# A change to a kernel

A Trainium2 kernel in raw Bass for eight cores. Each change is traced through the code before it is run; then its result is given, and at the end why.

## The inputs

From the reference program:

~~~python
kernel_name = 'mk_recurrent_d2_jaxref_r8_80c78b'
~~~

The reference program's inputs, by name, type and shape, before any split over the cores:

~~~text
L0_attn_x: float32 [1, 1024, 256]
L0_attn_Wq: float32 [256, 256]
L0_attn_bq: float32 [256]
L0_attn_Wk: float32 [256, 256]
L0_attn_bk: float32 [256]
L0_attn_Wv: float32 [256, 256]
L0_attn_bv: float32 [256]
L0_attn_Wo: float32 [256, 256]
L0_attn_bo: float32 [256]
L0_ffn_wq_gate: int32 [704, 256]
L0_ffn_s_gate: float32 [704]
L0_ffn_wq_up: int32 [704, 256]
L0_ffn_s_up: float32 [704]
L0_ffn_wq_down: int32 [256, 704]
L0_ffn_s_down: float32 [256]
L1_attn_Wq: float32 [256, 2048]
L1_attn_Wk: float32 [256, 512]
L1_attn_Wv: float32 [256, 512]
L1_attn_Wo: float32 [2048, 256]
L1_ffn_Wr: float32 [8, 256]
L1_ffn_Wg: float32 [8, 176, 256]
L1_ffn_Wu: float32 [8, 176, 256]
L1_ffn_Wd: float32 [8, 256, 176]
L1_ffn_Wsg: float32 [352, 256]
L1_ffn_Wsu: float32 [352, 256]
L1_ffn_Wsd: float32 [256, 352]
~~~

## The kernel

This version passes the check below. Parts that the changes do not touch are left out, as marked.

~~~python
from contextlib import ExitStack
from itertools import zip_longest
import numpy as np
import concourse.bass as bass
from concourse import mybir
F32, F32R = mybir.dt.float32, mybir.dt.float32r
F16, BF16, I32 = mybir.dt.float16, mybir.dt.bfloat16, mybir.dt.int32
ALU = mybir.AluOpType
ACT = mybir.ActivationFunctionType
AX = mybir.AxisListType
CORES = 8
P = 128
T = 1024
D = 256
NT = T // P
NK = D // P
HALF = 512
NC = T // HALF
EPS = 1e-5
MASKED = -3.0e38
H0, DH0 = 16, 16
SCALE0 = DH0 ** -0.5
# ... lines 23 to 29 left out
TOPK = 2
ZERO_POINT = 128.0
ROWS = T // CORES
ROWS_T = ROWS // NT
QB = 4
class Scope:
    def __init__(self, nc, tag=""):
        self.nc, self.tag, self.stack = nc, tag, ExitStack()
    def __enter__(self):
        self.stack.__enter__()
        return self
    def __exit__(self, *a):
        return self.stack.__exit__(*a)
    def sb(self, name, shape, dt):
        return self.stack.enter_context(self.nc.sbuf_tensor(self.tag + name, shape, dt))
    def ps(self, name, shape, dt=F32):
        return self.stack.enter_context(self.nc.psum_tensor(self.tag + name, shape, dt))
    def sem(self, name):
        return self.stack.enter_context(self.nc.semaphore(self.tag + name))
def f32(ap):
    return ap.bitcast(F32)
def three_pass(pe, out, terms, start=True, stop=True, check=True):
    n, last = 0, None
    for a_hi, a_lo, b_hi, b_lo in terms:
        for a, b in ((a_hi, b_hi), (a_hi, b_lo), (a_lo, b_hi)):
            last = pe.matmul(out, a, b, start=start and n == 0,
                             stop=stop and n == 3 * len(terms) - 1, skip_group_check=not check)
            n += 1
    return last
def project_values(pe, out, t, xn_hi, xn_lo, wv):
    cut = slice(t * P, t * P + P)
    three_pass(pe, out, [(xn_hi[:, k, cut], xn_lo[:, k, cut], wv["wv_hi"][:, k, :], wv["wv_lo"][:, k, :])
                         for k in range(NK)], stop=False)
    pe.matmul(out, wv["ident_r"][:, :], wv["bv_hi"][:, :], start=False, stop=False)
    return pe.matmul(out, wv["ident_r"][:, :], wv["bv_lo"][:, :], start=False, stop=True)
def norm_project0(nc, w, x0, xn_tok, xn_hi, xn_lo, ident, zero, qz, kz, vz, wv, v_raw):
    QK = 2 * H0 * DH0
    PAIR = 2
    PAIRS = NT // PAIR
    PROJ = 4
    LAG = PROJ - 1
    PER_BANK = NT // PROJ
    BY_DVE = 1
    with Scope(nc) as s:
# ... lines 74 to 98 left out
        def pairs(z):
            return z.rearrange("p h r d -> p (h r d)").rearrange("p (a c) -> p a c", c=P)
        def rotated(t, a, n):
            return rot[:, t % 2, a * D:a * D + D].rearrange("p (h d) -> p h d", h=H0)\
                .unsqueeze(2).broadcast_to([P, H0, n, DH0])
        def rows_to(b, t):
            at = slice(4 * (b % 2), 4 * (b % 2) + 4)
            return qz[:, t * P // HALF, at, t * P % HALF:t * P % HALF + P] if b < 2 else kz[:, at, tok(t)]
        def halves(t, a):
            z = (zq, zk)[a][:, t % 2]
            return (z[:, :, 0:2, :], z[:, :, 2:3, :]) if a == 0 else (z[:, :, 0:3:2, :], z[:, :, 1:2, :])
        with nc.Block() as block:
            @block.sync
            def _(sp):
                for sem, group in w["loads"]:
                    for out, src in group:
                        sp.dma_start(out, src).then_inc(sem, 16)
                for sem, group in w["loads"]:
                    sp.wait_ge(sem, 16 * len(group))
            @block.tensor
            def _(pe):
                def norm_transposed(b):
                    for t in range(PAIR * b, PAIR * b + PAIR):
                        pe.wait_ge(norm_done, t + 1)
                        for k in range(NK):
                            at = k * PAIR * P + t % PAIR * P
                            last = pe.transpose(tp[b][:, at:at + P], xn_tok[:, t, k * P:k * P + P], ident[:, :])
                    last.then_inc(xT_ready, 1)
                def project(t):
                    if t == 0:
                        pe.wait_ge(w_lo_done["pool"], 1)
                        pe.wait_ge(w_lo_done["dve"], 1)
                    if t >= PROJ:
                        pe.wait_ge(qk_done, t - PROJ + 1)
                    pe.wait_ge(lo_done, t // PAIR + 1)
                    three_pass(pe, proj[t % PROJ], [(xn_hi[:, k, tok(t)], xn_lo[:, k, tok(t)],
                                                           w["w0_hi"][:, k, :], w["w0_lo"][:, k, :]) for k in range(NK)])\
                        .then_inc(proj_ready, 1)
                def to_rows(t):
# ... lines 138 to 141 left out
                    for b in range(4):
                        if t == 0:
                            pe.wait_ge(lo_done, b + 1)
                        else:
                            pe.wait_ge(tp_dve if b < BY_DVE else tp_act,
                                       (t - 1) * BY_DVE + b + 1 if b < BY_DVE else (t - 1) * (4 - BY_DVE) + b - BY_DVE + 1)
                        z = pairs((zq if b < 2 else zk)[:, t % 2])
                        for j in range(4):
                            last = pe.transpose(tp[b][:, j * P:j * P + P], f32(z[:, 4 * (b % 2) + j, :]), ident[:, :])
                        last.then_inc(tp_ready, 1)
                def values(b):
                    pe.wait_ge(qk_done, NT - PROJ + b + 1)
                    pe.wait_ge(w_lo_done["pool"], 3)
                    for t in range(PER_BANK * b, PER_BANK * (b + 1)):
                        project_values(pe, proj[b][:, t % PER_BANK * D:t % PER_BANK * D + D], t, xn_hi, xn_lo, wv)
# ... lines 157 to 160 left out
                norm_transposed(PAIRS - 1)
                for t in range(1, NT + LAG):
                    if t < NT:
                        project(t)
                    if t >= LAG:
                        to_rows(t - LAG)
                    if NT - 1 <= t < NT - 1 + PROJ:
                        values(t - NT + 1)
            @block.vector
            def _(dve):
                def small(n):
# ... lines 172 to 175 left out
                    elif n == 1:
                        dve.wait_ge(sd_done, 1)
                        step = dve.reciprocal(y, sd)
                    else:
                        dve.wait_ge(small_done, n)
                        if n == 2:
# ... lines 182 to 184 left out
                        elif n == 4:
                            step = dve.tensor_scalar(y2, z, -0.5, 1.5, ALU.mult, ALU.add)
                        else:
                            step = dve.tensor_tensor(rstd, y, y2, ALU.mult)
                    step.then_inc(small_done, 1)
                def normed(t):
                    dve.wait_ge(small_done, 6)
                    dve.tensor_scalar(xn_tok[:, t, :], x0[:, t, :], mv[:, t, 0:1], ln[:, 5, t:t + 1],
                                      ALU.subtract, ALU.mult).then_inc(norm_done, 1)
                def norm_lo(b):
                    cut = slice(b * PAIR * P, (b + 1) * PAIR * P)
                    dve.wait_ge(hi_done, b + 1)
                    dve.tensor_tensor(xn_lo[:, :, cut], tp[b][:, :].rearrange("p (k c) -> p k c", k=NK),
                                      f32(xn_hi[:, :, cut]), ALU.subtract).then_inc(lo_done, 1)
# ... lines 199 to 206 left out
                for b in range(PAIRS):
# ... lines 208 to 213 left out
                    if b >= 1:
                        norm_lo(b - 1)
                for t in range(NT + LAG):
                    if t == 1:
                        norm_lo(PAIRS - 1)
                    if t < NT:
# ... lines 220 to 230 left out
                        def table(tab, lo):
                            v = tab[:, t, :, lo::2] if lo is not None else tab[:, t, :, :]
                            n = DH0 // 2 if lo is not None else DH0
                            return v.unsqueeze(2).broadcast_to([P, 2, H0, n])
                        dve.tensor_tensor(y1, x, table(w["rope_c"], None), ALU.mult).then_inc(terms_done, 1)
                        dve.tensor_tensor(y2[:, :, :, 0::2], x[:, :, :, 1::2], table(w["rope_s"], 0),
                                          ALU.mult).then_inc(terms_done, 1)
                        dve.tensor_tensor(y2[:, :, :, 1::2], x[:, :, :, 0::2], table(w["rope_s"], 1),
                                          ALU.mult).then_inc(terms_done, 1)
                    if t >= LAG:
                        for b in range(BY_DVE):
                            dve.wait_ge(tp_ready, 4 * (t - LAG) + b + 1)
                            dve.tensor_copy(rows_to(b, t - LAG), tp[b][:, :].rearrange("p (a c) -> p a c", a=4)).then_inc(tp_dve, 1)
            @block.gpsimd
            def _(pool):
# ... lines 246 to 307 left out
def attention0(nc, qz, kz, vz, v_raw, ident, diag_ident, diag_mask, diag_mask_t, att):
    PHASES = ((0, 0), (0, 1), (1, 0), (1, 1), (2, 0), (2, 1), (3, 1), (3, 0))
    HG = 4
    QBLOCKS = HALF // P
    MAX_UNITS = (
# ... lines 313 to 315 left out
    MAX_SLOT = ((24, 7, 16), (0, 16, 11, 24, 7, 20, 28))
    SLOTS = 32
    ROW_SLOTS = SLOTS // QBLOCKS
    EXP_UNITS = (
        (((0, 0, 512),), ((1, 128, 384), (3, 384, 128)), ((2, 256, 256),)),
        tuple(((j, 512, 512),) for j in range(5)) + (((5, 640, 384), (7, 896, 128)), ((6, 768, 256),)))
    NP = len(PHASES)
    COUNT = [HG * len(EXP_UNITS[c]) for _, c in PHASES]
    FIRST = [sum(COUNT[:p]) for p in range(NP)]
    ALL = sum(COUNT)
    units = [(p, u, hh) for p, (_, c) in enumerate(PHASES) for u in range(len(EXP_UNITS[c])) for hh in range(HG)]
    quads = [(p, u) for p, (_, c) in enumerate(PHASES) for u in range(len(EXP_UNITS[c]))]
    LAST_QUAD = [(FIRST[p] + COUNT[p]) // HG - 1 for p in range(NP)]
    LAG = 39
    LAG_PV = LAG + 6
    NB, NV, RING = 7, 4, 3
    pv_step = lambda quad: HG * quad + LAG_PV
    M_STEP = [FIRST[p] + COUNT[p] + 3 for p in range(NP)]
    T_STEP = [pv_step(LAST_QUAD[p]) + 3 for p in range(NP)]
    STEPS = T_STEP[-1] + 1
    width = lambda unit: sum(w for _, _, w in unit)
    ring_jobs = []
    for step in range(STEPS):
        ring_jobs += [("S", step)] if step < ALL else []
        ring_jobs += [("E", step - LAG)] if 0 <= step - LAG < ALL else []
        ring_jobs += [("m", p) for p in range(NP) if M_STEP[p] == step]
        ring_jobs += [("T", p) for p in range(NP) if T_STEP[p] == step]
    ring_index = {job: r for r, job in enumerate(ring_jobs)}
    with Scope(nc) as s:
        prob = s.sb("a0_prob", [P, RING, HG, HALF], F32)
        part = s.sb("a0_part", [P, 2, 2, HG, SLOTS], F32)
        neg = s.sb("a0_neg", [P, 2, HG * QBLOCKS], F32)
        neg_parts = s.sb("a0_neg_parts", [P, 2, 2, 2, HG // 2 * QBLOCKS], F32R)
        m_rows = s.sb("a0_m_rows", [2 * HG * QBLOCKS, 2, P], F32)
        o_sb = s.sb("a0_o_sb", [P, 2, HALF], F32)
        rinv = s.sb("a0_rinv", [P, 2, QBLOCKS, HG], F32)
        V = [v_raw[n // 2][:, n % 2 * HALF:n % 2 * HALF + HALF] for n in range(NV)]
        ring = [s.ps(f"a0_ring{b}", [P, HALF]) for b in range(NB - NV)] + V[::-1]
        O = s.ps("a0_O", [P, HALF])
        part_set, v_out = s.sem("a0_part_set"), s.sem("a0_v_out")
        pieces_ready, max_done, neg_done = s.sem("a0_pieces_ready"), s.sem("a0_max_done"), s.sem("a0_neg_done")
        neg_hi_done, neg_lo_done = s.sem("a0_neg_hi_done"), s.sem("a0_neg_lo_done")
        m_ready, m_done = s.sem("a0_m_ready"), s.sem("a0_m_done")
        m_placed = [s.sem(f"a0_m_placed{n}") for n in range(2)]
        scores_ready, exp_done = s.sem("a0_scores_ready"), s.sem("a0_exp_done")
        pv_done, o_done = s.sem("a0_pv_done"), s.sem("a0_o_done")
        t_ready, rinv_done, att_done = s.sem("a0_t_ready"), s.sem("a0_rinv_done"), s.sem("a0_att_done")
        def bank_of(job):
            return ring[ring_index[job] % NB]
        def by_side(hh):
            return hh % 2 * HG // 2 + hh // 2
        def by_slot(x):
            return x.rearrange("p (h b a) -> p h b a", b=2, a=2)
        def in_order(x):
            return x.rearrange("p (h a b) -> p h b a", a=2, b=2)
        def where(p, hh):
            h = HG * PHASES[p][0] + hh
            return h // 2, slice(64 * (h % 2), 64 * (h % 2) + 64)
        with nc.Block() as block:
            @block.sync
            def _(sp):
                for p, (g, c) in enumerate(PHASES):
                    sp.wait_ge(m_done, p + 1)
                    for side in range(2):
                        row = 64 * side + 3 * DH0
                        sp.dma_start(f32(qz[row:row + 2, c, HG // 2 * g:HG // 2 * (g + 1), :]),
                                     m_rows[HG * QBLOCKS * side:HG * QBLOCKS * (side + 1), p % 2, :])\
                            .then_inc(m_placed[p % 2], 16)
                for n in range(2):
                    sp.wait_ge(m_placed[n], 16 * NP)
            @block.tensor
            def _(pe):
                def bank_free(job):
                    r = ring_index[job]
                    if r >= NB:
                        kind, n = ring_jobs[r - NB]
                        pe.wait_ge({"S": max_done, "E": exp_done, "m": m_done, "T": att_done}[kind], n + 1)
                    elif r >= NB - NV:
                        pe.wait_ge(v_out, r - (NB - NV) + 1)
                    return ring[r % NB]
                def pieces(n):
                    p, u, hh = units[n]
                    pair, rows = where(p, hh)
                    bank, at = bank_free(("S", n)), 0
                    for i, k, w in MAX_UNITS[PHASES[p][1]][u]:
                        diag = (i + 1) * P == k + w
                        last = pe.matmul(bank[:, at:at + w], qz[rows, i // QBLOCKS, pair, i % QBLOCKS * P:i % QBLOCKS * P + P], kz[rows, pair, k:k + w],
                                         start=True, stop=not diag)
                        at += w
                        if diag:
                            yield
                            pe.matmul(bank[:, at - P:at], diag_ident[rows, 0, :], diag_mask[rows, 0, :],
                                      start=False, stop=False)
                            yield
                            last = pe.matmul(bank[:, at - P // 2:at], diag_ident[rows, 1, :],
                                             diag_mask[rows, 1, P // 2:P], start=False, stop=True)
                        if at == width(MAX_UNITS[PHASES[p][1]][u]):
                            last.then_inc(pieces_ready, 1)
                        yield
                def scores(n):
                    p, u, hh = units[n]
                    pair, rows = where(p, hh)
                    if n == FIRST[p]:
                        pe.wait_ge(m_placed[p % 2], 16 * 2 * (p // 2 + 1))
                    bank, at = bank_free(("E", n)), 0
                    for j, q, w in EXP_UNITS[PHASES[p][1]][u]:
                        last = pe.matmul(bank[:, at:at + w], kz[rows, pair, j * P:j * P + P],
                                         qz[rows, q // HALF, pair, q % HALF:q % HALF + w],
                                         start=True, stop=q != j * P)
                        if q == j * P:
                            yield
                            pe.matmul(bank[:, at:at + P // 2], diag_ident[rows, 0, :], diag_mask_t[rows, 0, 0:P // 2],
                                      start=False, stop=False)
                            yield
                            last = pe.matmul(bank[:, at:at + P], diag_ident[rows, 1, :], diag_mask_t[rows, 1, :],
                                             start=False, stop=True)
                        at += w
                        if at == width(EXP_UNITS[PHASES[p][1]][u]):
                            last.then_inc(scores_ready, 1)
                        yield
                def weighted(quad):
                    p, u = quads[quad]
                    g, c = PHASES[p]
                    pe.wait_ge(exp_done, HG * quad + HG)
                    if quad == 0:
                        pe.wait_ge(v_out, NV)
                    if u == 0 and p >= 1:
                        pe.wait_ge(o_done, p)
                    at, unit = 0, EXP_UNITS[c][u]
                    for n, (j, q, w) in enumerate(unit):
                        for hh in range(HG):
                            last = pe.matmul(O[32 * hh:32 * hh + 32, q - c * HALF:q - c * HALF + w], vz[:, j, HG * g + hh, :],
                                             prob[:, quad % RING, hh, at:at + w], start=u == 0,
                                             stop=quad == LAST_QUAD[p] and n == len(unit) - 1)
                        at += w
                    last.then_inc(pv_done, 1)
                def maxima_transposed(p):
                    pe.wait_ge(neg_lo_done, 2 * p + 2)
                    bank = bank_free(("m", p))
                    pe.transpose(bank[0:2 * HG * QBLOCKS, 0:P], f32(neg_parts[:, p % 2, :, :, :]).rearrange("p s n r -> p (s n r)"), ident[:, :]).then_inc(m_ready, 1)
                def heads_transposed(p):
                    pe.wait_ge(o_done, p + 1)
                    bank = bank_free(("T", p))
                    for b in range(QBLOCKS):
                        last = pe.transpose(bank[:, b * P:b * P + P], o_sb[:, p % 2, b * P:b * P + P], ident[:, :])
                    last.then_inc(t_ready, 1)
                for step in range(STEPS):
                    for _ in zip_longest(pieces(step) if step < ALL else (), scores(step - LAG) if 0 <= step - LAG < ALL else ()):
                        pass
                    for p in range(NP):
                        if M_STEP[p] == step:
                            maxima_transposed(p)
                    if step >= LAG_PV and (step - LAG_PV) % HG == 0 and (step - LAG_PV) // HG < len(quads):
                        weighted((step - LAG_PV) // HG)
                    for p in range(NP):
                        if T_STEP[p] == step:
                            heads_transposed(p)
            @block.scalar
            def _(act):
                for b in reversed(range(NV)):
                    act.activation(vz[:, 2 * b:2 * b + 2, :, 0:DH0], V[b].rearrange("p (t h d) -> p t h d", t=2, h=H0),
                                   ACT.Copy).then_inc(v_out, 1)
                for step in range(STEPS):
                    n = step - LAG
                    if 0 <= n < ALL:
                        p, u, hh = units[n]
                        w = width(EXP_UNITS[PHASES[p][1]][u])
                        act.wait_ge(scores_ready, n + 1)
                        if n // HG >= RING:
                            act.wait_ge(pv_done, n // HG - RING + 1)
                        act.activation(prob[:, n // HG % RING, hh, 0:w], bank_of(("E", n))[:, 0:w], ACT.Exp).then_inc(exp_done, 1)
                    for p in range(NP):
                        if M_STEP[p] == step:
                            act.wait_ge(m_ready, p + 1)
                            if p >= 2:
                                act.wait_ge(m_placed[p % 2], 16 * 2 * (p // 2))
                            act.activation(m_rows[:, p % 2, :], bank_of(("m", p))[0:2 * HG * QBLOCKS, 0:P], ACT.Copy)\
                               .then_inc(m_done, 1)
                        if pv_step(LAST_QUAD[p]) + 1 == step:
                            act.wait_ge(pv_done, LAST_QUAD[p] + 1)
                            if p >= 2:
                                act.wait_ge(t_ready, p - 1)
                            act.activation(o_sb[:, p % 2, :], O[:, :], ACT.Copy).then_inc(o_done, 1)
            @block.gpsimd
            def _(pool):
                pool.memset(part[:, :, :, :, :], MASKED).then_inc(part_set, 1)
                def negated(p):
                    side = [by_slot(neg[:, p % 2, HG // 2 * QBLOCKS * n:HG // 2 * QBLOCKS * (n + 1)]) for n in range(2)]
                    hi, lo = ([in_order(neg_parts[:, p % 2, n, part, :]) for n in range(2)] for part in range(2))
                    pool.wait_ge(neg_done, p + 1)
                    if p >= 2:
                        pool.wait_ge(m_ready, p - 1)
                    for n in range(2):
                        pool.tensor_copy(hi[n], side[n]).then_inc(neg_hi_done, 1)
                    for n in range(2):
                        pool.wait_ge(neg_hi_done, 2 * p + n + 1)
                        pool.tensor_tensor(lo[n], side[n], f32(hi[n]), ALU.subtract).then_inc(neg_lo_done, 1)
                for p in range(NP):
                    negated(p)
            @block.vector
            def _(dve):
                dve.wait_ge(part_set, 1)
                for step in range(STEPS):
                    if step < ALL:
                        p, u, hh = units[step]
                        g, c = PHASES[p]
                        w, slot = width(MAX_UNITS[c][u]), MAX_SLOT[c][u]
                        dve.wait_ge(pieces_ready, step + 1)
                        dve.tensor_reduce(part[:, c, g % 2, by_side(hh), slot:slot + w // P],
                                          bank_of(("S", step))[:, 0:w].rearrange("p (b x) -> p b x", x=P), AX.X,
                                          ALU.max).then_inc(max_done, 1)
                    for p, (g, c) in enumerate(PHASES):
                        end = FIRST[p] + COUNT[p]
                        if step == end - 1:
                            dve.wait_ge(max_done, end)
                            if p >= 2:
                                dve.wait_ge(neg_lo_done, 2 * (p - 1))
                            dve.tensor_reduce(neg[:, p % 2, :], part[:, c, g % 2, :, :]
                                              .rearrange("p h (r x) -> p (h r) x", x=ROW_SLOTS), AX.X, ALU.max, negate=True)\
                               .then_inc(neg_done, 1)
                        if T_STEP[p] == step:
                            sums = bank_of(("T", p))[:, :].rearrange("p (b h x) -> p b h x", b=QBLOCKS, h=HG)
                            dve.wait_ge(t_ready, p + 1)
                            dve.reciprocal(rinv[:, p % 2, :, :], sums[:, :, :, DH0]).then_inc(rinv_done, 1)
                            dve.wait_ge(rinv_done, p + 1)
                            dve.tensor_tensor(att[:, QBLOCKS * c:QBLOCKS * (c + 1), HG * DH0 * g:HG * DH0 * (g + 1)]
# ... lines 542 to 544 left out
def out0_project1(nc, att, w0, w1, s_down, sc, x0, s_tok, xn_hi, xn_lo, x_tok, xn_tok, ident, small, kT, v, qT, gate):
    UNITS = NC * FT0
    TH = NT // NC
    TB = HALF // D
    RU = 4
    half = lambda c: slice(c * HALF, c * HALF + HALF)
    tok = lambda t: slice(t * P, t * P + P)
    CH = 2 * F1
    CHUNKS = HID1 // CH
    HG = (FB1 + 3) // 4
    KVW = KV1 * DH1
    HH = DH1 // 2
    H_OPS = lambda c: 2 * min(c, CHUNKS - 1) + (c == CHUNKS)
    tp_jobs = [("K", t) for t in range(NT)] + [("H", n) for n in range(HG)] + [("Q", n) for n in range(KV1)]
    tp_index = {j: n for n, j in enumerate(tp_jobs)}
    with Scope(nc) as s:
# ... lines 561 to 580 left out
        bank = [s.ps(f"m_bank{b}", [P, HALF]) for b in range(8)]
        aT = bank[4:8]
        A, B = bank[4:6], bank[6:8]
        acc = bank[0:4]
        N = bank[0:2]
# ... lines 586 to 598 left out
        pick_done, xo_done = [s.sem(f"b1_pick_{n}") for n in ("hi", "lo")], s.sem("b1_xo_done")
        logits_ready, route, exp_done = s.sem("b1_logits_ready"), s.sem("b1_route"), s.sem("b1_exp_done")
        gate1_ready, up1_ready, silu1_done = s.sem("b1_gate_ready"), s.sem("b1_up_ready"), s.sem("b1_silu_done")
        h1_done, pad_done = s.sem("b1_h_done"), s.sem("b1_pad_done")
# ... lines 603 to 606 left out
        def wait_down(engine, n):
            if n % FT0 == FT0 - 1:
                engine.wait_ge(tile_ready, TH * (n // FT0 + 1))
            else:
                engine.wait_ge(down_done, n + 1 - n // FT0)
        with nc.Block() as block:
            @block.sync
            def _(sp):
                w1["load"](sp)
                sp.wait_ge(y_ready, NT // TB)
                w1["load_last"](sp)
            @block.tensor
            def _(pe):
                def attention_transposed(n):
                    c, k = n // NK, n % NK
                    for i in range(TH):
                        last = pe.transpose(aT[n][:, tok(i)], att[:, TH * c + i, k * P:k * P + P], ident[:, :])
                    last.then_inc(aT_ready, 1)
                def attention_out(b):
                    pe.wait_ge(a_lo_done, NK * (b * TB // TH + 1))
                    for t in range(TB * b, TB * b + TB):
                        last = three_pass(pe, acc_tile(t), [(a_hi[:, k, tok(t)], a_lo[:, k, tok(t)], wo_hi[:, k, :],
                                                             wo_lo[:, k, :]) for k in range(NK)])
                    last.then_inc(y_ready, 1)
# ... lines 631 to 657 left out
                def norm_transposed(t):
                    pe.wait_ge(norm_done, t + 1)
                    if t >= 2:
                        pe.wait_ge(lo_done, t - 1)
                    for k in range(NK):
                        last = pe.transpose(N[t % 2][:, k * P:k * P + P], xn_tok[:, t, k * P:k * P + P], ident[:, :])
                    last.then_inc(xT_ready, 1)
                def key_value(t):
                    if t == 0:
                        pe.wait_ge(w1["kv_split"], w1["kv_split_at"])
                        pe.wait_ge(h_done, UNITS)
                    if t >= 2:
                        pe.wait_ge(terms_done, 3 * (t - 1))
                        pe.wait_ge(v_done, t - 1)
                    pe.wait_ge(lo_done, t + 1)
                    for to, at, ready in ((A[t % 2], 0, k_ready), (B[t % 2], KVW, v_ready)):
                        three_pass(pe, to[:, 0:KVW], [(xn_hi[:, k, tok(t)], xn_lo[:, k, tok(t)],
                                                       w1["wkv_hi"][:, k, at:at + KVW], w1["wkv_lo"][:, k, at:at + KVW])
                                                      for k in range(NK)]).then_inc(ready, 1)
                def to_tp(kind, n):
                    m = tp_index[kind, n]
                    if m >= 2:
                        pe.wait_ge(tp_done, m - 1)
                    else:
                        pe.wait_ge(u_done, NT)
                    if kind == "H":
# ... lines 684 to 687 left out
                        for b in blocks:
                            last = pe.transpose(tp[m % 2][:, (b % 4) * P:(b % 4) * P + P], hh1[:, b * P:b * P + P],
                                                ident[:, :])
                    else:
                        r = n if kind == "K" else NT + n
                        pe.wait_ge(rot_done, r + 1)
                        for h in range(KV1):
# ... lines 695 to 697 left out
                def logits():
                    pe.wait_ge(xo_done, 1)
                    for k in range(NK):
                        last = pe.matmul(N[0][:, 0:E1], xoT[:, k, :], small["wr"][:, k, :], start=k == 0, stop=k == NK - 1)
                    last.then_inc(logits_ready, 1)
                def gate_up1(c):
                    if c >= 2:
                        pe.wait_ge(h1_done, H_OPS(c - 1))
                    else:
                        pe.wait_ge(terms_done, 3 * (NT - 1 + c))
                        pe.wait_ge(v_done, NT - 1 + c)
                    for to, wx, ready in ((A[c % 2], w1["wg"], gate1_ready), (B[c % 2], w1["wu"], up1_ready)):
                        for k in range(NK):
                            last = pe.matmul(to[:, 0:CH], xoT[:, k, :], wx[:, k, c * CH:c * CH + CH], start=k == 0,
                                             stop=k == NK - 1)
                        last.then_inc(ready, 1)
                def queries(n):
                    pe.wait_ge(h1_done, H_OPS(CHUNKS - 1 if n < 2 else CHUNKS))
                    for k in range(NK):
                        last = pe.matmul(q_bank[n][:, :], xoT[:, k, :], w1["wq"][:, k, n * KVW:n * KVW + KVW],
                                         start=k == 0, stop=k == NK - 1)
                    last.then_inc(q_ready, 1)
                def down1(blocks):
                    pe.wait_ge(tp_done, tp_index["H", HG - 1] + 1)
                    pe.wait_ge(route, 2)
                    for b in blocks:
                        last = pe.matmul(N[0][:, 0:D], hT[:, b, :], w1["wd"][:, b, :], start=b == 0, stop=b == FB1 - 1)
                    if b == FB1 - 1:
                        last.then_inc(down1_ready, 1)
# ... lines 727 to 730 left out
                for n in range(UNITS + 1):
                    if n < UNITS:
                        gate_up0(n)
                    else:
                        norm_transposed(0)
                        norm_transposed(1)
# ... lines 737 to 769 left out
            def _(act):
                def split_hi(t):
                    act.wait_ge(w0["loaded"][t], 16)
                    act.activation(w_hi[:, t, :], raw[:, t, :], ACT.Copy, bias=-ZERO_POINT).then_inc(w_hi_done, 1)
                def hidden0(n):
                    t = n % FT0
                    act.wait_ge(gate_ready, n + 1)
                    if n >= 2:
                        act.wait_ge(h_done, n - 1)
                    act.activation(sg[:, n % 2, :], A[n % 2][:, :], ACT.Silu, scale=sc[:, t, 0:1]).then_inc(silu_done, 1)
                    if n + 2 < FT0:
                        split_hi(n + 2)
                    act.wait_ge(h_done, n + 1)
                    if n >= 2:
                        wait_down(act, n - 2)
                    act.activation(h_hi[:, n % 2, :], hh[:, n % 2, :], ACT.Copy).then_inc(h_hi_done, 1)
                def ffn0_out(t):
                    act.wait_ge(u_done, t + 1)
                    act.activation(u[:, t % RU, :], u[:, t % RU, :], ACT.Silu).then_inc(g_done, 1)
                def deviation(c):
                    cut = slice(TH * c, TH * c + TH)
                    act.wait_ge(small_done, 6 * c + 1)
                    act.activation(ln[:, 1, cut], ln[:, 0, cut], ACT.Sqrt).then_inc(sd_done, 1)
                def norm_hi(t):
                    act.wait_ge(xT_ready, t + 1)
                    act.activation(xn_hi[:, :, tok(t)], N[t % 2][:, 0:D].rearrange("p (k c) -> p k c", k=NK), ACT.Copy)\
                       .then_inc(hi_done, 1)
                def values(t):
                    act.wait_ge(v_ready, t + 1)
                    act.activation(v[:, t, :], B[t % 2][:, 0:KVW], ACT.Copy).then_inc(v_done, 1)
                def from_tp(kind, n):
# ... lines 801 to 805 left out
                    elif kind == "Q":
                        act.activation(qT[:, n, :, :, :].rearrange("p a h i -> p h a i"),
                                       tp[m % 2][:, :].rearrange("p (h a i) -> p h a i", h=GH1, a=QB), ACT.Copy)\
                           .then_inc(tp_done, 1)
                    else:
                        full = min(4, FB1 - 4 * n)
                        act.activation(hT[:, 4 * n:4 * n + full, :], blocks[:, 0:full, :], ACT.Copy).then_inc(tp_done, 1)
                def silu1(c):
                    act.wait_ge(gate1_ready, c + 1)
                    if c >= 2:
                        act.wait_ge(h1_done, H_OPS(c - 1))
                    act.activation(sg1[:, c % 2, :], A[c % 2][:, 0:CH], ACT.Silu).then_inc(silu1_done, 1)
# ... lines 818 to 841 left out
                act.wait_ge(route, 2)
                act.activation(e[:, 1, :], e[:, 0, :], ACT.Exp).then_inc(exp_done, 1)
                silu1(0)
                from_tp("K", NT - 2)
# ... lines 846 to 861 left out
            def _(pool):
                w1["split"](pool)
                def gated(t):
                    pool.wait_ge(g_done, t + 1)
                    if t == 0:
                        pool.wait_ge(y_done, NT // TB)
                    pool.tensor_tensor(u[:, t % RU, :], u[:, t % RU, :], s_tok[:, t, :], ALU.mult).then_inc(prod_done, 1)
                def rotate(r):
                    pool.wait_ge(terms_done, 3 * r + 3)
                    if r >= 2:
                        job = ("K", r - 2) if r - 2 < NT else ("Q", r - 2 - NT)
                        pool.wait_ge(tp_ready, tp_index[job] + 1)
                    pool.tensor_tensor(rot[:, r % 2, :], t1[:, r % 2, :], t2[:, r % 2, :], ALU.add).then_inc(rot_done, 1)
# ... lines 875 to 881 left out
            def _(dve):
                def split_lo(t):
                    dve.wait_ge(w_hi_done, t + 1)
                    dve.scalar_tensor_tensor(w_lo[:, t, :], raw[:, t, :], -ZERO_POINT, f32(w_hi[:, t, :]), ALU.add,
                                             ALU.subtract).then_inc(w_lo_done, 1)
# ... lines 887 to 900 left out
                def scaled(t):
                    dve.wait_ge(tile_ready, t // 2 * 2 + 2)
                    if t >= RU:
                        dve.wait_ge(x_done, t - RU + 1)
                    dve.tensor_tensor(u[:, t % RU, :], acc_tile(t), s_down[:, :], ALU.mult).then_inc(u_done, 1)
                def layer0_out(t):
                    dve.wait_ge(prod_done, t + 1)
                    if t == 0:
                        dve.wait_ge(w1["kv_split"], w1["kv_split_at"])
                    dve.tensor_tensor(x_tok[:, t, :], u[:, t % RU, :], x0[:, t, :], ALU.add).then_inc(x_done, 1)
                def norm_stats(t):
                    dve.wait_ge(x_done, t + 1)
                    dve.bn_stats(stats[:, t, :], x_tok[:, t, :]).then_inc(stats_done, 1)
                def norm_aggr(t):
                    dve.wait_ge(stats_done, t + 1)
                    dve.bn_aggr(mv[:, t, :], stats[:, t, :]).then_inc(aggr_done, 1)
                def norm_small(c, n):
# ... lines 918 to 922 left out
                    elif n == 1:
                        dve.wait_ge(sd_done, c + 1)
                        step = dve.reciprocal(y, sd)
                    else:
                        dve.wait_ge(small_done, 6 * c + n)
                        if n == 2:
# ... lines 929 to 931 left out
                        elif n == 4:
                            step = dve.tensor_scalar(y2, z, -0.5, 1.5, ALU.mult, ALU.add)
                        else:
                            step = dve.tensor_tensor(rstd, y, y2, ALU.mult)
                    step.then_inc(small_done, 1)
                def normed(t):
                    dve.wait_ge(small_done, 6 * (t // TH + 1))
                    dve.tensor_scalar(xn_tok[:, t, :], x_tok[:, t, :], mv[:, t, 0:1], ln[:, 5, t:t + 1],
                                      ALU.subtract, ALU.mult).then_inc(norm_done, 1)
                def norm_lo(t):
                    dve.wait_ge(hi_done, t + 1)
                    dve.tensor_tensor(xn_lo[:, :, tok(t)], N[t % 2][:, 0:D].rearrange("p (k c) -> p k c", k=NK),
                                      f32(xn_hi[:, :, tok(t)]), ALU.subtract).then_inc(lo_done, 1)
                def rope(r, x, table, n):
# ... lines 946 to 955 left out
                    elif n == 1:
                        term = dve.tensor_tensor(swapped[:, :, 0:HH], heads[:, :, HH:DH1], wide(sin[:, 0:HH], KV1), ALU.mult)
                    else:
                        term = dve.tensor_tensor(swapped[:, :, HH:DH1], heads[:, :, 0:HH], wide(sin[:, HH:DH1], KV1),
                                                 ALU.mult)
                    term.then_inc(terms_done, 1)
                def rope_k(t, terms=(0, 1, 2)):
                    dve.wait_ge(k_ready, t + 1)
                    for n in terms:
                        rope(t, A[t % 2], w1["rope_k"][:, t, :], n)
                def pick(c, steps):
                    own = slice(c * P // NC, (c + 1) * P // NC)
                    for n in steps:
                        for part, src in enumerate((xn_hi, xn_lo)):
                            cols = f32(src[:, :, :]).rearrange("p k (r c) -> p k r c", c=CORES)[:, :, own, n]
                            if n == 0:
                                dve.wait_ge(lo_done, TH * (c + 1))
                                step = dve.tensor_scalar(xo[part][:, :, own], cols, small["pick"][:, 0:1], None, ALU.mult)
                            else:
                                dve.wait_ge(pick_done[part], CORES * c + n)
                                step = dve.scalar_tensor_tensor(xo[part][:, :, own], cols, small["pick"][:, n:n + 1],
# ... lines 977 to 1039 left out
                def chain(instruction):
                    step[0] += 1
                    instruction.then_inc(route, 1)
                    dve.wait_ge(route, step[0])
# ... lines 1044 to 1046 left out
                chain(dve.tensor_scalar(e[:, 0, :], lt, sm[:, 0:1], None, ALU.subtract))
                dve.wait_ge(exp_done, 1)
                chain(dve.tensor_reduce(sm[:, 0:1], e[:, 1, :], AX.X, ALU.add))
                chain(dve.reciprocal(sm[:, 1:2], sm[:, 0:1]))
# ... lines 1051 to 1056 left out
                chain(dve.tensor_tensor(cmp[:, 2, :], cmp[:, 1, :], small["earlier"][:, :], ALU.mult))
# ... lines 1058 to 1076 left out
def attention1(nc, x_tok, sel, kT, v, qT, gate, ident, ident_bf, mask, wo_dram, out):
    UNITS = KV1 * QB
    KEYS = T // QB
# ... lines 1080 to 1085 left out
    PER = first_chunk[QB] // 2
    RP = 4
    PV_STEP = 2 * QB - 1
    O_STEP, Y_STEP = PV_STEP + QB, PV_STEP + QB + 1
    with Scope(nc) as s:
# ... lines 1091 to 1100 left out
        S = [s.ps(f"a1_S{b}", [P, 2 * HALF]) for b in range(2)]
        X = [s.ps(f"a1_X{b}", [P, HALF]) for b in range(2)]
        O = s.ps("a1_O", [P, HALF])
        Y = s.ps("a1_Y", [P, HALF])
        own_ready, own_done = s.sem("a1_own_ready"), s.sem("a1_own_done")
        wo_loaded, stored = s.sem("a1_wo_loaded"), s.sem("a1_stored")
        scores_ready, max_done, exp_done = s.sem("a1_scores_ready"), s.sem("a1_max_done"), s.sem("a1_exp_done")
# ... lines 1108 to 1110 left out
        def chunk_copies(u, odd):
            for m in range(first_chunk[u], first_chunk[u + 1]):
                if m % 2 == odd:
                    j = 4 * (m - first_chunk[u])
                    n = min(4, blocks(u) - j)
                    yield m, pT[u // QB % 2][:, j:j + n, u % QB, :], X[m % 2][:, 0:n * P].rearrange("p (a c) -> p a c", c=P)
        with nc.Block() as block:
            @block.sync
            def _(sp):
                sp.dma_start(wo[:, :, :], wo_dram).then_inc(wo_loaded, 16)
                sp.wait_ge(end, 2)
                sp.dma_start(out, res[:, :]).then_inc(stored, 16)
                sp.wait_ge(stored, 16)
            @block.tensor
            def _(pe):
                def scores(u):
                    g, a, n = u // QB, u % QB, length(u)
                    if u >= 2:
                        pe.wait_ge(exp_done, u - 1)
                    for at in range(0, n, HALF):
                        to = min(at + HALF, n)
                        pe.matmul(S[u % 2][:, at:to], qT[:, g, a, :, :].rearrange("p h i -> p (h i)"),
                                  kT[:, g, at:to], start=True, stop=to != n)
                    pe.matmul(S[u % 2][:, n - KEYS:n], ident_bf[:, :], mask[:, :], start=False, stop=True)\
                        .then_inc(scores_ready, 1)
                def own_rows(t):
                    pe.matmul(Y[:, 0:D], sel[:, t, :], x_tok[:, t, :], start=t == 0, stop=t == NT - 1)\
                        .then_inc(own_ready, 1)
                def prob_transposed(u, part):
                    pe.wait_ge(norm_done, u + 1)
                    for m in range(first_chunk[u], first_chunk[u + 1])[part:part + 1]:
                        if m >= 2:
                            pe.wait_ge((x_act_done, x_dve_done)[m % 2], m // 2)
                        j = 4 * (m - first_chunk[u])
                        for b in range(j, min(j + 4, blocks(u))):
                            last = pe.transpose(X[m % 2][:, (b - j) * P:(b - j) * P + P],
                                                prob[:, u % RP, b * P:b * P + P], ident[:, :])
                        last.then_inc(x_ready, 1)
                def attend(g, part):
                    pe.wait_ge(x_act_done, PER * (g + 1))
                    pe.wait_ge(x_dve_done, PER * (g + 1))
                    if g:
                        pe.wait_ge(o_done, g)
                    for j in range(NT // QB * part, NT // QB * (part + 1)):
                        a = j // 2
                        last = pe.matmul(O[:, a * P:QB * P], v[:, j, g * DH1:g * DH1 + DH1],
                                         pT[g % 2][:, j, a:QB, :].rearrange("p a c -> p (a c)"),
                                         start=j == 0, stop=j == NT - 1)
                    if part == QB - 1:
                        last.then_inc(o_ready, 1)
                def project_out(h):
                    if h == 0:
                        pe.wait_ge(wo_loaded, 16)
                        pe.wait_ge(own_done, 1)
                    pe.wait_ge(o_done, h // GH1 + 1)
                    last = pe.matmul(Y[:, 0:D], oT[:, h, :], wo[:, h, :], start=h == 0, stop=h == KV1 * GH1 - 1)
                    if h == KV1 * GH1 - 1:
                        last.then_inc(y_ready, 1)
# ... lines 1169 to 1182 left out
            def _(act):
                for step in range(Y_STEP + KV1 * GH1):
                    if 1 <= step < UNITS + 1:
                        u = step - 1
                        n = length(u)
                        act.wait_ge(max_done, u + 1)
                        if u >= RP:
                            act.wait_ge(x_ready, first_chunk[u - RP + 1])
                        act.activation(prob[:, u % RP, 0:n], S[u % 2][:, 0:n], ACT.Exp, bias=neg_max[:, u:u + 1],
                                       accum_out=sums[:, u:u + 1]).then_inc(exp_done, 1)
                    if 4 <= step < UNITS + 4:
                        u = step - 4
# ... lines 1195 to 1209 left out
            def _(dve):
                for step in range(UNITS + 3):
                    if step < UNITS:
                        u = step
                        dve.wait_ge(scores_ready, u + 1)
                        dve.tensor_reduce(neg_max[:, u:u + 1], S[u % 2][:, 0:length(u)], AX.X, ALU.max, negate=True)\
                           .then_inc(max_done, 1)
                    if 1 <= step < UNITS + 1:
                        u = step - 1
                        dve.wait_ge(exp_done, u + 1)
                        dve.reciprocal(rinv[:, u:u + 1], sums[:, u:u + 1]).then_inc(rinv_done, 1)
                        dve.wait_ge(rinv_done, u + 1)
# ... lines 1222 to 1311 left out
            def load_f0(sp):
                for t in range(FT0):
                    sp.dma_start(raw_f0[:, t, :], a["wf0"][:, t, :]).then_inc(f0_loaded[t], 16)
                sp.dma_start(raw_kv, a["wkv1"]).then_inc(kv_loaded, 16)
# ... lines 1316 to 1324 left out
                def load_weight(sp, name):
                    full = wts[name]
                    sp.dma_start(full[(slice(None),) * len(full.shape)], a[name]).then_inc(wts_loaded, 16)
                def load_layer1(sp):
                    load_f0(sp)
                    for name in names:
                        if name != "wq":
                            load_weight(sp, name)
                def load_queries1(sp):
                    load_weight(sp, "wq")
                    sp.wait_ge(wts_loaded, 16 * len(names))
                def split_kv(pool):
                    pool.wait_ge(kv_loaded, 16)
                    for k in range(NK):
                        pool.tensor_tensor(wkv_hi[:, k, :], raw_kv[:, k, :],
                                           zero[:, :].broadcast_to([P, 2 * KV1 * DH1]), ALU.add).then_inc(kv_split, 1)
                        pool.wait_ge(kv_split, 2 * k + 1)
                        pool.tensor_tensor(wkv_lo[:, k, :], raw_kv[:, k, :], f32(wkv_hi[:, k, :]), ALU.subtract)\
                            .then_inc(kv_split, 1)
# ... lines 1344 to 1350 left out
def build_program(shapes):
    nc = bass.Bass("TRN2", target_bir_lowering=False)
    a = {n: nc.dram_tensor(f"in_{n}", shape, dt, kind="ExternalInput").ap() for n, (shape, dt) in shapes.items()}
    a["out"] = nc.dram_tensor("out_x", (ROWS, D), F32, kind="ExternalOutput").ap()
    build(nc, a)
    return nc
# ... lines 1357 to 1360 left out
    def tables(half):
        inv = f(1.0) / f(10000.0) ** (np.arange(half, dtype=f) / f(half))
        ang = (pos[:, None] * inv[None, :]).astype(f)
        return np.cos(ang.astype(np.float64)).astype(f), np.sin(ang.astype(np.float64)).astype(f)
# ... lines 1365 to 1368 left out
        both = np.stack([tab * f(SCALE0), tab], 1)
# ... lines 1370 to 1377 left out
    for core in range(CORES):
# ... lines 1379 to 1388 left out
def _rows(w):
    return np.ascontiguousarray(w.reshape(w.shape[0] // P, P, w.shape[1]).transpose(1, 0, 2))
def _ffn0_tiles(wg, wu, wd):
    def pad(w):
        out = np.zeros((FT0 * P, D), w.dtype)
        out[:w.shape[0]] = w
        return out.reshape(FT0, P, D)
    def up(w):
        return pad(w).reshape(FT0, P, NK, P).transpose(0, 3, 2, 1).reshape(FT0, P, NK * P)
    return np.ascontiguousarray(np.concatenate([pad(wd.T), up(wg), up(wu)], 2).transpose(1, 0, 2))
# ... lines 1399 to 1430 left out
~~~

## The check

Each version is built for the chip and then run in the instruction-level simulator with its race detector on. The run must end, and the outputs must be finite and agree with the reference within bounds. A version can fail by a data race, a semaphore race, a deadlock, NaN or inf, wrong values, a read of memory that it has not written, or a refusal by the build. The simulator fills memory that was never written with NaN and refuses most reads of bytes that still belong to an earlier tile.

## Change 1, to the kernel above

~~~diff
--- before.py
+++ after.py
@@ -334,10 +334,16 @@
     T_STEP = [pv_step(LAST_QUAD[p]) + 3 for p in range(NP)]
     STEPS = T_STEP[-1] + 1
     width = lambda unit: sum(w for _, _, w in unit)
+    def units_at(step):
+        n = step - LAG
+        if step < LAG:
+            return [m for m in (step, step + 1) if m < LAG] if step % 2 == 0 else [], []
+        if step < ALL:
+            return [step], [n]
+        return [], [m for m in (n, n + 1) if m < ALL] if n % 2 else []
     ring_jobs = []
     for step in range(STEPS):
-        ring_jobs += [("S", step)] if step < ALL else []
-        ring_jobs += [("E", step - LAG)] if 0 <= step - LAG < ALL else []
+        ring_jobs += [("S", m) for m in units_at(step)[0]] + [("E", m) for m in units_at(step)[1]]
         ring_jobs += [("m", p) for p in range(NP) if M_STEP[p] == step]
         ring_jobs += [("T", p) for p in range(NP) if T_STEP[p] == step]
     ring_index = {job: r for r, job in enumerate(ring_jobs)}
@@ -460,7 +466,8 @@
                         last = pe.transpose(bank[:, b * P:b * P + P], o_sb[:, p % 2, b * P:b * P + P], ident[:, :])
                     last.then_inc(t_ready, 1)
                 for step in range(STEPS):
-                    for _ in zip_longest(pieces(step) if step < ALL else (), scores(step - LAG) if 0 <= step - LAG < ALL else ()):
+                    for_max, for_exp = units_at(step)
+                    for _ in zip_longest(*(pieces(n) for n in for_max), *(scores(n) for n in for_exp)):
                         pass
                     for p in range(NP):
                         if M_STEP[p] == step:
~~~

### Trace

1. Hunks in order.
 - Constants of `attention0`: adds `units_at(step)`, returning the S units and the E units of a step.
 - `ring_jobs`: the S and E jobs come from `units_at`, so `ring_index`, and with it the PSUM bank of every job, is renumbered.
 - PE loop: `zip_longest` interleaves all generators from `units_at`, either two `pieces`, one of each, or two `scores`. Semaphores touched: `pieces_ready`, `scores_ready`, the `m_placed` wait in `scores`, and the waits inside `bank_free`. The ACT, DVE, Pool and SP code is unchanged.

2. Numbers. COUNT is 12 for c=0 and 28 for c=1. PHASES gives COUNT = 12, 28, 12, 28, 12, 28, 28, 12, so ALL = 160. FIRST = 0, 12, 40, 52, 80, 92, 120, 148. M_STEP = 15, 43, 55, 83, 95, 123, 151, 163. LAST_QUAD = 2, 9, 12, 19, 22, 29, 36, 39. T_STEP = 56, 84, 96, 124, 136, 164, 192, 204. STEPS = 205.

3. Is every unit issued once? The conditional binds tighter than the comma, so both return forms are pairs of lists. Steps 0, 2, ..., 36 give S (0,1) to (36,37), and step 38 gives only 38. Steps 39 to 159 give S 39..159 and E 0..120. Step 160 has n=121, giving E (121,122). Steps 162, 164, ... continue, up to step 198 with n=159 alone. Coverage is complete, and `ring_jobs` uses the same order, so no `ring_index` key is missing.

4. Does the bank numbering agree among engines? PE reaches a bank through `ring[r % NB]`, and ACT and DVE through `bank_of(job)`, both from the new `ring_index`. At step 0, S0 and S1 take ring 0 and 1. S3 has r=3 and waits `v_out` 1; ACT evacuates V[3] first, and ring[3] is V[3]. That is consistent.

5. Can PE block on itself through `bank_free`? Running backwards from E122 (step 160): E121, E120, S159, E119, S158, E118, S157. It waits for S157, which was issued at step 157. Running backwards from E128 (step 166): E127, T5, E126, E125, M7, E124, E123. It waits `exp_done` 124. ACT reaches E123 in its own step 162, and the `pv_done` it needs is 123//4-3+1 = 28, set by weighted(27) at step 153. Every awaited job was issued in an earlier step, so no cycle appears.

6. Early S units at M steps. At step 14 PE issues S14 and S15, and at step 15 it issues M0, waiting `neg_lo_done` 2. DVE reduces phase 0 at its step 11, which needs S0..11. All are issued, so this closes.

7. Are two `pieces` in one step safe in their signals? Pairs (n, n+1) with n even lie within one group of four, as every FIRST is a multiple of 4, so both have the same `u` and the same number of yields. The even unit is issued first at each round, so its `last.then_inc(pieces_ready, 1)` comes first. The Trainium skill's TensorE page states that matmuls complete in program order. DVE's `wait_ge(pieces_ready, step + 1)` therefore still means unit `step`. The two heads sit on partitions 0-63 and 64-127 and write different banks, so row tiles do not share a bank.

8. Are two `scores` in one step safe in their signals? Here n is odd, so pairs are (hh=1, hh=2) and (hh=3, next quad's hh=0). The second kind crosses a unit boundary, and yield counts may differ. Count the matmuls per unit from `EXP_UNITS`, with three when `q == j * P` and one otherwise:
 - c=1: u0..u3: 1 each; u4 (4,512,512): 3; u5 (5,640,384),(7,896,128): 6; u6 (6,768,256): 3.
 - c=0: u0: 3; u1 (1,128,384),(3,384,128): 6; u2: 3.

9. Walk the crossing pairs. 123|124, 127|128 and 131|132 have 1 and 1. 135|136 has 1 and 3, and 139|140 has 3 and 6; the first ends first. 143|144 has 6 and 3; the second ends first. 147|148 has 3 and 3. 151|152 has 3 and 6. 155|156 has 6 and 3; again the second ends first.

10. Follow 143|144, at step 182. PE issues A1 (143, `bank[:, 0:384]`), B1, A2, B2, A3, B3, A4 (143, `bank[:, 384:512]`), A5, A6. B3 carries `then_inc(scores_ready, 1)` because `at == width` at 256. A6 carries the increment for 143. Before this pair the semaphore reads 143, from units 0..142. B3 completes and makes it 144. A6 makes it 145.

11. What does ACT wait for? For n=143 it runs `act.wait_ge(scores_ready, n + 1)`, a wait for 144. B3 satisfies it. ACT then reads `bank_of(("E", n))[:, 0:w]` with w=512, covering columns 384:512 that A4, A5 and A6 still write. Does another ACT wait hold it? `wait_ge(pv_done, 143//4 - 3 + 1)` = 33 concerns weighted(32), at PE step 173, earlier. Its previous instruction is the exp of 142, which needs only scores already issued. Nothing orders A4..A6 before ACT's read. Even disjoint columns would collide, since the PSUM page says TensorE writing and ScalarE reading one bank × quadrant is an error.

12. Is this a semaphore race instead? All increments of `scores_ready` come from PE, in order, so it is always B3 that meets 144. The count is deterministic; what is unordered is the bank access. Pair 155|156 repeats the fault at step 194. Values of the diagonal block in `prob` could be stale or unmasked as well, but that follows from the race.

13. Remaining places. E148 waits `m_placed[1]` 128 at step 186, well after M7 at step 163, so it closes. weighted(quad) at step 4*quad+45 waits `exp_done` 4*quad+4, whose scores were issued by step 4*quad+42, so no block arises. The masks use separate row halves and are only read. The lines left out inside `MAX_UNITS` do not matter, as paired S units share `u`.

14. Forecast: the certain fault is the swapped completion of units 143 and 144. ACT's exp read of unit 143's bank is unordered with PE's last three matmuls there. No deadlock or earlier fault appears before it, so the race detector should report a data race on that PSUM bank.

Verdict before the run: it fails with a data race (chance of passing: 3 in 100).

### Result

The version failed with a data race.

~~~text
PsumBankConflict: PSUM bank conflict (core 0): Activation READ(a0_ring2) and the earlier PE WRITE(a0_ring2) both use PSUM bank 6, partitions 0-31, and nothing orders them: the earlier instruction is PE instruction #1291 and engine Activation is only synchronized with PE instructions through #1288.
Prior Instruction I-2211 :  PE Matmult out=[dt.float32@a0_ring2_set+384:[[512, 128], [1, 128]]] in=[dt.bfloat16@diag_mask_t_set+16512:[[256, 64], [1, 128]], dt.bfloat16@diag_ident_set+16512:[[256, 64], [1, 128]]] start_tensor_calc=False stop_tensor_calc=True tile_size=(64, 128) tile_position=(64, 0)  update:S[a0_scores_ready]++1
Current Instruction I-2794 : ACT Activation out=[dt.float32@a0_prob_set+5632:[[6144, 128], [1, 512]]] in=[dt.float32@a0_ring2_set:[[512, 128], [1, 512]], 0, 1, 0] func=ActivationFunctionType.Exp  update:S[a0_exp_done]++1
~~~

## Trying a fix

Steps 10 and 11 found this. `a0_prob` offset 5632 is slot 2, hh=3, which fits unit 143; PE's write at `a0_ring2`+384 is its last masked matmul, carrying `scores_ready`. Tail pairs must stay inside one quad, so that both units have equal yields; 155|156 is cured too.

~~~diff
--- before.py
+++ after.py
@@ -341,5 +341,7 @@
         if step < ALL:
             return [step], [n]
-        return [], [m for m in (n, n + 1) if m < ALL] if n % 2 else []
+        if step == ALL:
+            return [], [n]
+        return [], [n, n + 1] if n % 2 == 0 and n < ALL else []
     ring_jobs = []
     for step in range(STEPS):
~~~

Step 160 issues 121 alone; steps 161 to 197 issue (122,123) to (158,159), each unit once. Both units of a pair share `u`, so the even one signals first. The renumbered ring is the risk: E122 waits for S157, E131 for m7, E132 for T5, and T7 for T6, all issued in earlier steps. `weighted` needs 4*quad+3, issued by step 4*quad+41. No cycle is visible, so a pass is likely. Chance of passing: 93 in 100.

The patched version passed the check.

The pass confirms that the swapped signal is gone and that the renumbered ring runs; no chip ran it. This cures the fault and keeps nineteen tail pairs, with 121 alone instead of 159. "Tail pairs must stay inside one quad" is too strong: a separate count per parity would also serve. "issued by step 4*quad+41" holds from quad 30; for quads 0 to 29 it is 4*quad+42, still before `weighted`.

## Why change 1 failed

One cumulative count names a unit only if units finish in index order, since `act.wait_ge(scores_ready, n + 1)` asks for a number of signals, whoever gave them. In the original kernel each step issued at most one scores unit, so index order held by itself. On a chip the exp could also take incomplete scores, beside the collision that the PSUM page describes (not run).

The trace in hindsight. The forecast before the first run was right. The deciding steps that hold are 8 to 11: the matmul counts per unit, then the pair in which the shorter unit supplies the awaited count. Step 1 is wrong that the bank of every job is renumbered: the order of `ring_jobs` differs from the original only in that E126 now precedes T5 and E154 precedes T6, so only these four jobs change number. Step 7 rightly cleared the paired `pieces`, although `MAX_UNITS` is partly left out, since equal `u` is enough. The failing run stopped at the first fault, so the repeat in step 12 was never shown by a run; the patched version forms neither pair. Its pass covers the ring order of the patched tail, not that of the failing tail that step 5 followed.

To carry over. When a change interleaves producers that signal one counting semaphore, compare their instruction counts for every pair, including pairs that cross a group boundary: if the later unit can finish first, a wait for n + 1 no longer means unit n is complete.
